# A change to a kernel

A Trainium2 kernel in Tile for eight cores. Each change is traced through the code before it is run; then its result is given, and at the end why.

## The inputs

From the reference program:

~~~python
kernel_name = 'mk_vit_tower_postln_d1_tok_img1024_r4_8a078d'
~~~

The reference program's inputs, by name, type and shape, before any split over the cores:

~~~text
x: bfloat16 [16, 3, 96, 96]
L0_tok_W: bfloat16 [768, 256]
L0_attn_ln1_g: bfloat16 [256]
L0_attn_ln1_b: bfloat16 [256]
L0_attn_Wqkv: bfloat16 [256, 768]
L0_attn_bqkv: bfloat16 [768]
L0_attn_Wo: bfloat16 [256, 256]
L0_attn_bo: bfloat16 [256]
L0_attn_ln2_g: bfloat16 [256]
L0_attn_ln2_b: bfloat16 [256]
L0_attn_W1: bfloat16 [256, 1024]
L0_attn_b1: bfloat16 [1024]
L0_attn_W2: bfloat16 [1024, 256]
L0_attn_b2: bfloat16 [256]
L0_ffn_W1: bfloat16 [8, 256, 1024]
L0_ffn_b1: bfloat16 [8, 1024]
L0_ffn_W2: bfloat16 [8, 1024, 256]
L0_ffn_b2: bfloat16 [8, 256]
L0_ffn_Wr: bfloat16 [256, 8]
L0_ffn_br: bfloat16 [8]
~~~

## The kernel

This version passes the check below.

~~~python
import numpy as np
import ml_dtypes
from concourse import bass, mybir
from concourse.libnrt import PhysicalAddress, get_dma_mask_from_physical, logical_to_physical_core_id
from concourse.masks import make_identity
BF = mybir.dt.bfloat16
F32 = mybir.dt.float32
U32 = mybir.dt.uint32
ACT = mybir.ActivationFunctionType
ALU = mybir.AluOpType
AX = mybir.AxisListType
EPS = 1e-5
GRP = [list(range(8))]
_PHYS = [logical_to_physical_core_id(lg, 0, trn_type="TRN2") for lg in range(128)]
PARTNER = {_PHYS[lg]: _PHYS[lg ^ 1] for lg in range(128)}
NEG = -1e30
def input_shard_spec():
    return {"x": (("core_a", "core_b", "hbm"), None, None, None)}
CL = {}
def _consts():
    parts = []
    off = 0
    def add(name, a):
        nonlocal off
        full = np.zeros((128, a.shape[1]), np.float32)
        full[: a.shape[0]] = a
        CL[name] = (off, a.shape[1])
        off += a.shape[1]
        parts.append(full)
    t = np.arange(72)
    n = t % 36
    b = t // 36
    p = np.arange(128)
    d = p % 16
    inv = 1.0 / 10000.0 ** (np.arange(0, 16, 2, dtype=np.float64) / 16)
    ang = n[None, :] * inv[d % 8][:, None]
    add("cos", np.cos(ang))
    add("sin", np.sin(ang) * np.where(d < 8, -1.0, 1.0)[:, None])
    add("hm8", p[:, None] // 16 == np.arange(8)[None, :])
    k36 = np.arange(36)
    add("mS", np.where(k36[None, :] <= n[:, None], 0.0, NEG))
    add("mT", np.where((b[:, None] == b[None, :]) & (n[:, None] <= n[None, :]), 0.0, NEG))
    ip = np.zeros((72, 128))
    ip[t, b * 64 + n] = 1
    add("ip", ip)
    d36 = np.zeros((128, 36))
    for bb in range(2):
        d36[bb * 64 + k36, k36] = -1
    add("d36", d36)
    add("bs", p[:, None] // 64 == np.arange(2)[None, :])
    CL["split"] = off
    add("io8", np.tile(np.arange(8), (128, 1)))
    add("one", np.ones((128, 1)))
    sl = np.arange(256)
    add("ers", np.tile((sl % 32) * 8 + sl // 32, (128, 1)))
    add("e40", np.tile((32 + np.arange(40)) * 8, (128, 1)))
    add("u8", (t[:, None] < t[None, :]) * 8.0)
    CL["blk"] = off
    add("blk0", (np.arange(4)[:, None] == np.arange(128)[None, :] // 32) * 1.0)
    CL["perm"] = off
    for hb in range(2):
        add(f"perm{hb}", np.tile(np.arange(8) ^ (4 * hb), (128, 1)))
    return np.concatenate(parts, axis=1).astype(ml_dtypes.bfloat16)
def kernel(tc, ins, outs):
    nc = tc.nc
    V, G, A, T, SY = nc.vector, nc.gpsimd, nc.scalar, nc.tensor, nc.sync
    out = outs[0]
    cdat = _consts()
    cdram = nc.inline_tensor(cdat, name="cst")
    from contextlib import ExitStack
    ET = mybir.EngineType
    with ExitStack() as es:
        es.enter_context(tc.manual_schedule(engines={ET.PE, ET.Activation, ET.DVE}))
        wp = es.enter_context(tc.tile_pool(name="wp", bufs=1))
        oall = wp.tile([72, 8, 256], BF, name="oall")
        zt = wp.tile([128, 512], BF, name="zt")
        V.memset(zt[:], 0.0)
        V.memset(oall[:], 0.0)
        yd = wp.tile([128, 2, 2, 128], BF, name="yd")
        zrecv = wp.tile([128, 256], BF, name="zrecv")
        cc = es.enter_context(
            tc.collective(replica_groups=GRP, shared_outs=[oall[:], yd[:], zrecv[:]], sems=3)
        )
        s1, s2, s3 = cc.sems
        def to_partner(dst, src, sem):
            n_eng = 0
            for arm in tc.SwitchCoreId([ET.Pool], n=128):
                phys = PARTNER[arm.pa.phys]
                pa = PhysicalAddress.from_phys(phys)
                mask = get_dma_mask_from_physical(arm.pa.phys, phys)
                n_eng = bin(mask).count("1")
                cc.remote_dma(dst, src, remote_sem=sem, pid=pa.pnc, routing_id=pa.rid, dma_engine_mask=mask)
            cc.wait_inc(sem, n_eng, acquire=[dst])
        xr = wp.tile([96, 6, 96], BF, name="xr")
        wt = wp.tile([96, 8, 256], BF, name="wt")
        idt = wp.tile([128, 128], BF, name="idt")
        make_identity(nc, idt[:])
        cst = wp.tile([128, CL["blk"]], BF, name="cst_sb")
        blk = wp.tile([128, 128], BF, name="blk")
        perm = wp.tile([72, 8], BF, name="perm")
        G.memset(blk[:], 0.0)
        wq = wp.tile([128, 2, 768], BF, name="wq")
        wo = wp.tile([128, 2, 256], BF, name="wo")
        w1 = wp.tile([128, 2, 1024], BF, name="w1")
        w2 = wp.tile([128, 8, 256], BF, name="w2")
        e1 = wp.tile([128, 8, 1024], BF, name="e1")
        e2 = wp.tile([128, 4, 8, 256], BF, name="e2")
        f1 = wp.tile([128, 2, 1024], BF, name="f1")
        f2 = wp.tile([128, 8, 256], BF, name="f2")
        b1t = wp.tile([128, 4, 128], BF, name="b1t")
        b2t = wp.tile([128, 256], BF, name="b2t")
        fb1 = wp.tile([8, 128], BF, name="fb1")
        fb2 = wp.tile([1, 256], BF, name="fb2")
        G.memset(b1t[:], 0.0)
        G.memset(b2t[:], 0.0)
        wr = wp.tile([128, 2, 8], BF, name="wr")
        rwa_ = wp.tile([128, 640], F32, name="rwa")
        rwb_ = wp.tile([128, 512], F32, name="rwb")
        V.memset(rwa_[:], 0.0)
        G.memset(rwb_[:], 0.0)
        rwa, rwb = rwa_[:].bitcast(BF), rwb_[:].bitcast(BF)
        RA = {"L0_attn_bqkv": 0, "L0_attn_ln1_g": 1, "L0_attn_ln1_b": 2}
        RB = {"L0_attn_bo": 0, "L0_attn_ln2_g": 1, "L0_attn_ln2_b": 2, "L0_attn_b1": 3, "L0_attn_b2": 4,
              "L0_ffn_br": 7}
        def C(nm, p=128):
            if nm == "I":
                return idt[0:p, :]
            o, w = CL[nm]
            return cst[0:p, o : o + w]
        def sel(i, n):
            return C("I")[:, i : i + 1].to_broadcast([128, n])
        def ld(eng, dst, src):
            eng.dma_start(out=dst, in_=src)
        def lr(eng, rw, i, key):
            src = ins[key]
            n = src.shape[-1]
            ld(eng, rw[i : i + 1, 0:n], src[0:1, :] if len(src.shape) == 2 else src[:].unsqueeze(0))
        sp = es.enter_context(tc.tile_pool(name="sp", bufs=1))
        ebase = sp.tile([72, 8], F32, name="ebase")
        epst = sp.tile([72, 1], F32, name="epst")
        G.memset(epst[:], EPS)
        G.memset(ebase[:], float(np.e))
        v17 = sp.tile([72, 16, 17], BF, name="v17")
        G.memset(v17[:], 1.0)
        qbf = sp.tile([128, 1216], BF, name="qbf")
        G.memset(qbf[:, 1152:1216], 0.0)
        split = CL["split"]
        for q_ in range(6):
            ld((SY, A)[q_ % 2], xr[q_ * 16 : q_ * 16 + 16], ins["x"][q_ // 3, q_ % 3].rearrange("(g p) w -> p g w", p=16))
        A.preload_act_table_set("natural_log_exp_and_others")
        ld(SY, wt[:], ins["L0_tok_W"].rearrange("(i q) h -> q i h", q=96))
        ld(SY, wq[:], ins["L0_attn_Wqkv"].rearrange("(k p) n -> p k n", p=128))
        pid = SY.partition_id()
        half = pid % 2
        for k_ in ("L0_attn_ln1_g", "L0_attn_ln1_b"):
            lr(SY, rwa, RA[k_], k_)
        ld(SY, cst[:, 0:split], cdram[:, 0:split])
        lr(SY, rwa, 0, "L0_attn_bqkv")
        ld(SY, w1[:], ins["L0_attn_W1"].rearrange("(k p) n -> p k n", p=128))
        ld(SY, wo[:], ins["L0_attn_Wo"].rearrange("(k p) n -> p k n", p=128))
        def rows(*ks):
            for k_ in ks:
                lr(SY, rwb, RB[k_], k_)
        def ew1(j):
            ld(SY, e1[:, 2 * j : 2 * j + 2, :], ins["L0_ffn_W1"][bass.ds(half * 4 + j, 1)].rearrange("e (k p) n -> p (e k) n", p=128))
        rows("L0_attn_ln2_g", "L0_attn_ln2_b")
        ld(SY, w2[:], ins["L0_attn_W2"].rearrange("(k p) n -> p k n", p=128))
        rows("L0_attn_bo", "L0_attn_b2")
        ew1(0)
        rows("L0_attn_b1", "L0_ffn_br")
        ew1(1)
        ld(SY, wr[:], ins["L0_ffn_Wr"].rearrange("(k p) n -> p k n", p=128))
        ld(SY, cst[0:72, split:], cdram[0:72, split : CL["blk"]])
        ew1(2)
        ld(SY, perm[:], cdram[0:72, bass.ds(half * 8 + CL["perm"], 8)])
        ld(SY, blk[0:4], cdram[0:4, CL["blk"] : CL["perm"]])
        ew1(3)
        ld(SY, b1t[0:8], ins["L0_ffn_b1"][bass.ds(half * 4, 4)].rearrange("e (f p) -> f e p", p=128))
        ld(SY, b2t[0:4], ins["L0_ffn_b2"][bass.ds(half * 4, 4), :])
        for j in range(4):
            ld(SY, e2[:, j], ins["L0_ffn_W2"][bass.ds(half * 4 + j, 1)].rearrange("e (f p) n -> p (e f) n", p=128))
        wsw = wp.tile([128, 2, 512], BF, name="wsw")
        sv = wq[:, :, 0:512].rearrange("p k (h x e) -> p k h x e", x=2, e=8)
        dv = wsw[:].rearrange("p k (h x e) -> p k h x e", x=2, e=8)
        for k in range(2):
            for x in range(2):
                G.tensor_copy(out=dv[:, k, :, x, :], in_=sv[:, k, :, 1 - x, :])
        bsv = rwa[0:1, 0:512].rearrange("p (h x e) -> p h x e", x=2, e=8)
        bdv = rwa[0:1, 768:1280].rearrange("p (h x e) -> p h x e", x=2, e=8)
        for x in range(2):
            G.tensor_copy(out=bdv[:, :, x, :], in_=bsv[:, :, 1 - x, :])
        hm_ = sp.tile([128, 8, 72], BF, name="hm_")
        G.tensor_copy(out=hm_[:], in_=C("hm8").unsqueeze(2).to_broadcast([128, 8, 72]))
        d36x = sp.tile([128, 36, 8], BF, name="d36x")
        G.tensor_copy(out=d36x[:], in_=C("d36").unsqueeze(2).to_broadcast([128, 36, 8]))
        ph1 = es.enter_context(ExitStack())
        px = ph1.enter_context(tc.psum_pool(name="px", bufs=1))
        ph2 = ExitStack()
        junk = ph2.enter_context(tc.psum_pool(name="pj", bufs=1)).tile([128, 512], F32, name="junk")
        jt = [junk]
        def warm(*ns):
            for n in ns:
                T.matmul(jt[0][:, 0:n], zt[:, 0:128], zt[:, 0:n], start=True, stop=True, skip_group_check=True)
        pools = [ph2.enter_context(tc.psum_pool(name="pp", bufs=5))]
        def ps(nm, shape, dt=F32):
            return pools[0].tile(shape, dt, name=nm, tag="ps")
        def lnorm(i, xin, o, table=None):
            st = sp.tile([72, 6], F32, name=f"st{i}")
            mv = sp.tile([72, 2], F32, name=f"mv{i}")
            ve = sp.tile([72, 1], F32, name=f"ve{i}")
            rs = sp.tile([72, 1], F32, name=f"rs{i}")
            V.bn_stats(out=st[:], in_=xin)
            V.bn_aggr(out=mv[:], in_=st[:])
            A.activation(out=ve[:], in_=mv[:, 1:2], func=ACT.Ln, bias=epst[:])
            A.activation(out=rs[:], in_=ve[:], func=ACT.Exp, scale=-0.5)
            if table:
                A.preload_act_table_set(table)
            V.tensor_scalar(out=o, in0=xin, scalar1=mv[:, 0:1], scalar2=rs[:], op0=ALU.subtract, op1=ALU.mult)
        def transpose2(i, src, between=0):
            pt = [ps(f"pt{i}{k}", [128, 72], BF) for k in range(2)]
            for k in range(2):
                if k and between:
                    warm(between)
                T.transpose(pt[k][:], src[:, k * 128 : k * 128 + 128], C("I", 72)[:, 0:72])
            return pt
        warm(*[512] * 9)
        xp = sp.tile([96, 16, 36], BF, name="xp")
        xsrc = xr[:].rearrange("p g (x w) -> p w g x", w=16)
        xdst = xp[:].rearrange("p w (g x) -> p w g x", g=6)
        V.tensor_copy(out=xdst[:, 0:9], in_=xsrc[:, 0:9])
        A.activation(out=xdst[:, 9:16], in_=xsrc[:, 9:16], func=ACT.Copy)
        xpf = xp[:].rearrange("p w s -> p (w s)")
        S = sp.tile([96, 2, 288], BF, name="S")
        for hf in range(2):
            pt = ps(f"ptx{hf}", [96, 3, 96], BF)
            for j in range(3):
                c0 = j * 192 + hf * 96
                T.transpose(pt[:, j, :], xpf[:, c0 : c0 + 96], C("I", 96)[:, 0:96])
            dst = S[:, hf, :].rearrange("p (r j) -> p j r", j=3)
            if hf == 0:
                V.tensor_copy(out=dst, in_=pt[:])
            else:
                A.activation(out=dst, in_=pt[:], func=ACT.Copy)
        X1f = px.tile([128, 512], F32, name="X1")
        X3f = px.tile([128, 512], F32, name="X3")
        X1, X3 = X1f[0:72, 0:256], X3f[0:72, 0:256]
        warm(512, 256)
        def embed(dst, src, start, stop, ks=(0, 2, 4, 6, 1, 3, 5, 7)):
            for i in ks:
                lhs = src[:, i % 2, :].rearrange("p (n i) -> p i n", i=4)[:, i // 2, :]
                T.matmul(dst, lhs, wt[:, i, :], start=(start and i == 0), stop=(stop and i == 7), skip_group_check=True)
        embed(X1, S, True, True)
        cp1 = ps("cp1", [128, 4])
        cols1 = sp.tile([128, 4], F32, name="cols1")
        n1 = sp.tile([72, 256], BF, name="n1")
        lnorm(1, X1, n1[:])
        embed(X3, S, True, False)
        embed(X3, S, False, False, (0, 2, 4, 6))
        for i in range(2):
            for k in range(2):
                T.matmul(cp1[:, 2 * i + k : 2 * i + k + 1], rwa[:, k * 128 : k * 128 + 128], sel(i + 1, 1), start=True, stop=True)
        embed(X3, S, False, False, (1, 3, 5, 7))
        qk = ps("qk", [128, 4, 72])
        sw = ps("sw", [128, 4, 72])
        pt1 = transpose2(1, n1)
        for dst, o in ((qk, 0), (sw, 768)):
            for c in range(4):
                T.matmul(dst[:, c], rwa[:, o + c * 128 : o + c * 128 + 128], sel(0, 72), start=(c == 0), stop=False, skip_group_check=True)
        V.tensor_copy(out=cols1[:], in_=cp1[:])
        nT = sp.tile([128, 2, 72], BF, name="nT")
        V.tensor_scalar(out=nT[:, 0], in0=pt1[0][:], scalar1=cols1[:, 0:1], scalar2=cols1[:, 2:3], op0=ALU.mult, op1=ALU.add)
        A.activation(out=nT[:, 1], in_=pt1[1][:], func=ACT.Identity, scale=cols1[:, 1:2], bias=cols1[:, 3:4])
        for dst, swap in ((qk, False), (sw, True)):
            for c in range(4):
                for k in range(2):
                    T.matmul(dst[:, c], (wsw if swap else wq)[:, k, c * 128 : c * 128 + 128], nT[:, k], start=False, stop=(k == 1), skip_group_check=True)
        vps = ps("vps", [72, 256])
        T.matmul(vps[:], sel(0, 72), rwa[:, 512:768], start=True, stop=False)
        for k in range(2):
            T.matmul(vps[:], nT[:, k], wq[:, k, 512:768], start=False, stop=(k == 1))
        t1 = sp.tile([128, 4, 72], BF, name="t1")
        t2 = sp.tile([128, 4, 72], BF, name="t2")
        r = sp.tile([128, 4, 72], BF, name="r")
        cosb = C("cos").unsqueeze(1).to_broadcast([128, 4, 72])
        sinb = C("sin").unsqueeze(1).to_broadcast([128, 4, 72])
        V.tensor_tensor(out=t1[:], in0=qk[:], in1=cosb, op=ALU.mult)
        V.tensor_tensor(out=t2[:], in0=sw[:], in1=sinb, op=ALU.mult)
        V.tensor_tensor(out=r[:], in0=t1[:], in1=t2[:], op=ALU.add)
        A.activation(out=v17[:, :, 0:16], in_=vps[:].rearrange("p (h d) -> p h d", d=16), func=ACT.Copy)
        qb = qbf[:, 0:1152].rearrange("p (c h t) -> p c h t", c=2, h=8)
        hm = hm_[:]
        for c in range(2):
            V.tensor_tensor(out=qb[:, c], in0=r[:, c].unsqueeze(1).to_broadcast([128, 8, 72]), in1=hm, op=ALU.mult)
        m = sp.tile([128, 16], BF, name="m")
        md = sp.tile([128, 2, 36, 8], BF, name="md")
        scs = []
        for c in range(2):
            sc = ps(f"sc{c}", [128, 8, 36])
            scs.append(sc)
            T.matmul(sc[:], C("ip", 72), C("mS", 72).unsqueeze(1).to_broadcast([72, 8, 36]), start=True, stop=False,
                     skip_group_check=True)
        sTs = [ps(f"sT{g}", [72, 2, 4, 36]) for g in range(4)]
        def sT_mask(g):
            T.matmul(sTs[g][:], C("I", 72)[:, 0:72], C("mT", 72).rearrange("p (b q) -> p b q", b=2).unsqueeze(2).to_broadcast([72, 2, 4, 36]),
                     start=True, stop=False, skip_group_check=True)
        def sT_main(g):
            T.matmul(sTs[g][:], r[:, 2 + g // 2, :],
                     qb[:, g // 2, (g % 2) * 4 : (g % 2) * 4 + 4, :].rearrange("p h (b q) -> p b h q", b=2),
                     start=False, stop=False, skip_group_check=True)
        for g in range(3):
            sT_mask(g)
        warm(256, 256)
        for c in range(2):
            sc = scs[c]
            for hh in range(8):
                for b in range(2):
                    q0 = (c * 8 + hh) * 72 + b * 36
                    T.matmul(sc[b * 64 : b * 64 + 64, hh, :], qbf[:, q0 : q0 + 64],
                             r[:, 2 + c, b * 36 : b * 36 + 36], start=False, stop=True, skip_group_check=True)
            V.tensor_reduce(out=m[:, c * 8 : c * 8 + 8], in_=sc[:], axis=AX.X, op=ALU.max)
            V.tensor_tensor(out=md[:, c], in0=d36x[:], in1=m[:, c * 8 : c * 8 + 8].unsqueeze(1).to_broadcast([128, 36, 8]), op=ALU.mult)
        for g in range(3):
            sT_main(g)
        sT_mask(3)
        sT_main(3)
        pT = sp.tile([72, 16, 72], BF, name="pT")
        for g in range(4):
            for b in range(2):
                T.matmul(sTs[g][:, b], C("bs")[:, b : b + 1].to_broadcast([128, 72]), md[:, g // 2, :, (g % 2) * 4 : (g % 2) * 4 + 4].rearrange("p j h -> p h j"), start=False, stop=True, skip_group_check=True)
            if g == 1:
                T.matmul(X1, sel(0, 72), rwb[:, 0:256], start=False, stop=False, skip_group_check=True)
            A.activation(out=pT[:, g * 4 : g * 4 + 4].rearrange("p h (b q) -> p b h q", b=2), in_=sTs[g][:], func=ACT.Exp, scale=0.25)
        on = sp.tile([72, 256], BF, name="on")
        for c in range(2):
            ops_ = ps(f"ops{c}", [72, 8, 17])
            for hh in range(8):
                T.matmul(ops_[:, hh, :], pT[:, c * 8 + hh, :], v17[:, c * 8 + hh, :], start=True, stop=True)
            T.matmul(X3, sel(4 * c, 72), rwb[:, 0:256], start=False, stop=False, skip_group_check=True)
            rz = sp.tile([72, 8], F32, name=f"rz{c}")
            V.reciprocal(out=rz[:], in_=ops_[:, :, 16])
            V.tensor_tensor(out=on[:, c * 128 : c * 128 + 128].rearrange("p (h d) -> p h d", d=16), in0=ops_[:, :, 0:16],
                            in1=rz[:].unsqueeze(2).to_broadcast([72, 8, 16]), op=ALU.mult)
        cp2 = ps("cp2", [128, 4])
        cols2 = sp.tile([128, 4], F32, name="cols2")
        lst = [(1, 0), (1, 1), (2, 0), (2, 1)]
        for i, (ri, k) in enumerate(lst):
            T.matmul(cp2[:, i : i + 1], rwb[:, k * 128 : k * 128 + 128], sel(ri, 1), start=True, stop=True)
        V.tensor_copy(out=cols2[:], in_=cp2[:])
        ph2.close()
        pb = ph1.enter_context(tc.psum_pool(name="pb", bufs=1, reuse_waits="tile"))
        hps = [pb.tile([128, 8, 64], F32, name=f"hps{g}") for g in range(4)]
        pools[0] = ph1.enter_context(tc.psum_pool(name="pc", bufs=2, reuse_waits="tile"))
        jt[0] = hps[3][:].rearrange("p f s -> p (f s)")
        pto = transpose2(2, on, 512)
        oT = sp.tile([128, 2, 72], BF, name="oT")
        V.tensor_copy(out=oT[:, 0], in_=pto[0][:])
        A.activation(out=oT[:, 1], in_=pto[1][:], func=ACT.Copy)
        for k in range(2):
            T.matmul(X1, oT[:, k], wo[:, k, :], start=False, stop=(k == 1), skip_group_check=True)
        for k in range(2):
            T.matmul(X3, oT[:, k], wo[:, k, :], start=False, stop=False, skip_group_check=True)
        def bias_h(g):
            T.matmul(hps[g][:], b1t[:, g, :], C("I")[:, 0:8].unsqueeze(2).to_broadcast([128, 8, 64]),
                     start=True, stop=False, skip_group_check=True)
        warm(512, 512, 512, 512)
        gps = [hps[g][:].rearrange("p f s -> p (f s)")[:, 0:144].rearrange("p (f t) -> p f t", f=2) for g in range(4)]
        for f in range(8):
            T.matmul(gps[f // 2][:, f % 2], rwb[:, f * 128 : f * 128 + 128], sel(3, 72), start=(f % 2 == 0), stop=False, skip_group_check=True)
        n2 = sp.tile([72, 256], BF, name="n2")
        lnorm(2, X1, n2[:], "gelu_and_others")
        pt2 = transpose2(3, n2)
        mT = sp.tile([128, 2, 72], BF, name="mT")
        V.tensor_scalar(out=mT[:, 0], in0=pt2[0][:], scalar1=cols2[:, 0:1], scalar2=cols2[:, 2:3], op0=ALU.mult, op1=ALU.add)
        V.tensor_scalar(out=mT[:, 1], in0=pt2[1][:], scalar1=cols2[:, 1:2], scalar2=cols2[:, 3:4], op0=ALU.mult, op1=ALU.add)
        gT = sp.tile([128, 8, 72], BF, name="gT")
        def w2a(g):
            for f in (2 * g, 2 * g + 1):
                T.matmul(X3, gT[:, f], w2[:, f, :], start=False, stop=(f == 7), skip_group_check=True)
        for f in range(8):
            T.matmul(gps[f // 2][:, f % 2], w1[:, 0, f * 128 : f * 128 + 128], mT[:, 0], start=False, stop=False, skip_group_check=True)
        for g in range(4):
            for f in (2 * g, 2 * g + 1):
                T.matmul(gps[g][:, f % 2], w1[:, 1, f * 128 : f * 128 + 128], mT[:, 1], start=False, stop=True, skip_group_check=True)
            A.activation(out=gT[:, g * 2 : g * 2 + 2], in_=gps[g], func=ACT.Gelu)
        for g in range(4):
            w2a(g)
        A.preload_act_table_set("natural_log_exp_and_others")
        yb = sp.tile([72, 256], BF, name="yb")
        lnorm(3, X3, yb[:], "gelu_and_others")
        for g in range(4):
            bias_h(g)
        jt[0] = X1f[:]
        warm(512, 512, 512)
        pt3 = ps("pt3", [128, 2, 72], BF)
        for k in range(2):
            T.transpose(pt3[:, k, :], yb[:, k * 128 : k * 128 + 128], C("I", 72)[:, 0:72])
        yT = sp.tile([128, 2, 72], BF, name="yT")
        V.tensor_copy(out=yT[:], in_=pt3[:])
        lps = ps("lps", [72, 8])
        T.matmul(lps[:], sel(7, 72), rwb[:, 0:8], start=True, stop=False)
        warm(512, 256)
        for k in range(2):
            T.matmul(lps[:], yT[:, k], wr[:, k, :], start=False, stop=(k == 1))
        mx = sp.tile([72, 8], F32, name="mx")
        ix = sp.tile([72, 8], U32, name="ix")
        V.max(out=mx[:], in_=lps[:])
        V.max_index(out=ix[:], in_max=mx[:], in_values=lps[:])
        oh = sp.tile([72, 8], BF, name="oh")
        V.tensor_tensor(out=oh[:], in0=perm[:], in1=ix[:, 0:1].to_broadcast([72, 8]), op=ALU.is_equal)
        ld_ = sp.tile([72, 8], F32, name="ld_")
        V.tensor_scalar(out=ld_[:], in0=lps[:], scalar1=mx[:, 0:1], scalar2=None, op0=ALU.subtract)
        ex = sp.tile([72, 8], F32, name="ex")
        rps = ps("rps", [72, 8])
        T.matmul(rps[:], C("I", 72)[:, 0:72], C("io8", 72), start=True, stop=False)
        warm(512, 512, 256)
        T.matmul(rps[:], C("u8", 72), oh[:], start=False, stop=True)
        op_ = ps("op_", [128, 8])
        T.matmul(op_[:], C("one", 72)[:, 0:1].to_broadcast([72, 128]), oh[:], start=True, stop=True)
        sj = sp.tile([72, 8], F32, name="sj")
        sl = sp.tile([72, 1], F32, name="sl")
        V.tensor_tensor_reduce(out=sj[:], in0=oh[:], in1=rps[:], scale=1.0, scalar=0.0, op0=ALU.mult, op1=ALU.add, accum_out=sl[:])
        warm(512, 512)
        P = sp.tile([72, 256], BF, name="P")
        V.tensor_scalar(out=P[:], in0=C("ers", 72), scalar1=sl[:, 0:1], scalar2=None, op0=ALU.is_equal)
        zbk = [X1f, X3f]
        hfl = [hps[g][:].rearrange("p f s -> p (f s)") for g in range(2)]
        zps = [(X1f[:, 0:128], hfl[0][:, 0:128]), (X3f[:, 0:128], hfl[1][:, 0:128])]
        gt = sp.tile([72, 1], F32, name="gt")
        ysend = sp.tile([128, 2, 128], BF, name="ysend")
        gE = sp.tile([128, 4, 8, 64], BF, name="gE")
        zs = sp.tile([128, 2, 256], BF, name="zs")
        Pg = sp.tile([72, 256], BF, name="Pg")
        PgT = sp.tile([128, 2, 72], BF, name="PgT")
        keys = sp.tile([1, 8], F32, name="keys")
        kmx = sp.tile([1, 8], F32, name="kmx")
        kix = sp.tile([1, 8], U32, name="kix")
        top = sp.tile([1, 8], mybir.dt.int32, name="top")
        gix = sp.tile([1, 8], mybir.dt.int32, name="gix")
        def bias_z(g):
            for h in range(2):
                T.matmul(zps[g][h], blk[:], b2t[:, 128 * h : 128 * h + 128], start=True, stop=False, skip_group_check=True)
        def w1mm(j):
            for f in range(8):
                for k in range(2):
                    T.matmul(hps[j][:, f].rearrange("p (s n) -> p s n", s=2), e1[:, 2 * j + k, f * 128 : f * 128 + 128],
                             yd[:, :, k, j * 32 : j * 32 + 32], start=False, stop=(k == 1), skip_group_check=True)
        def w2mm(g):
            for h in range(2):
                cs = slice(128 * h, 128 * h + 128)
                for f in range(8):
                    for j in range(4):
                        T.matmul(zps[g][h][32 * j : 32 * j + 32, :], gE[:, j, f, 32 * g : 32 * g + 32], e2[:, j, f, cs],
                                 start=False, stop=(f == 7), skip_group_check=True)
                V.tensor_copy(out=zs[:, g, cs], in_=zps[g][h])
        dps = []
        for k in range(2):
            dps.append(zbk[k][:, 0:256])
            T.matmul(dps[k], yb[:, k * 128 : k * 128 + 128], P[:], start=True, stop=True)
        jt[0] = ps("junk2", [128, 512])[:]
        warm(512, 512, 512, 512, 512)
        V.tensor_copy(out=ysend[:, 0], in_=dps[0][:, 128:256])
        A.activation(out=ysend[:, 1], in_=dps[1][:, 128:256], func=ACT.Copy)
        to_partner(yd[:, 1], ysend[:], s1)
        V.tensor_copy(out=yd[:, 0, 0], in_=dps[0][:, 0:128])
        A.activation(out=yd[:, 0, 1], in_=dps[1][:, 0:128], func=ACT.Copy)
        G.tensor_tensor(out=ex[:], in0=ebase[:], in1=ld_[:], op=ALU.pow)
        V.scalar_tensor_tensor(out=keys[:], in0=op_[0:1], scalar=8.0, in1=perm[0:1], op0=ALU.mult, op1=ALU.add)
        V.max(out=kmx[:], in_=keys[:])
        V.tensor_copy(out=top[:], in_=kmx[:])
        V.max_index(out=kix[:], in_max=kmx[:], in_values=keys[:])
        V.tensor_scalar(out=gix[:], in0=top[:], scalar1=7, scalar2=None, op0=ALU.bitwise_and)
        es_ = sp.tile([72, 1], F32, name="es_")
        V.tensor_reduce(out=es_[:], in_=ex[:], axis=AX.X, op=ALU.add)
        V.reciprocal(out=gt[:], in_=es_[:])
        V.tensor_scalar(out=Pg[:], in0=P[:], scalar1=gt[:], scalar2=None, op0=ALU.mult)
        for j in range(4):
            w1mm(j)
            if j < 3:
                A.activation(out=gE[:, j], in_=hps[j][:], func=ACT.Gelu)
            else:
                for g in (1, 0):
                    A.activation(out=gE[:, j, :, 32 * g : 32 * g + 32], in_=hps[j][:, :, 32 * g : 32 * g + 32], func=ACT.Gelu)
        for g in range(2):
            bias_z(1 - g)
        ptp = ps("ptp", [128, 2, 72], BF)
        for g in range(2):
            T.transpose(ptp[:, g, :], Pg[:, g * 128 : g * 128 + 128], C("I", 72)[:, 0:72])
        V.tensor_copy(out=PgT[:], in_=ptp[:])
        fps = ps("fps", [72, 256])
        spare = ps("spare", [128, 512])
        T.matmul(fps[:], C("I", 72)[:, 0:72], yb[:], start=True, stop=False, skip_group_check=True)
        topv = nc.values_load(top[0:1, 0:1], engines=[ET.PE, ET.Activation, ET.DVE], min_val=0, max_val=583,
                              skip_runtime_bounds_check_because="the value is only compared")
        w2mm(1)
        to_partner(zrecv[:], zs[:, 1], s2)
        sv_, sp_, sa_, sd_ = (tc.alloc_semaphore(n) for n in ("ovf_v", "ovf_p", "ovf_a", "ovf_d"))
        sle = sp.tile([72, 1], F32, name="sle")
        P2 = sp.tile([72, 40], BF, name="P2")
        Pg2 = sp.tile([72, 40], BF, name="Pg2")
        yd2 = sp.tile([128, 2, 40], BF, name="yd2")
        gE2 = sp.tile([128, 8, 40], BF, name="gE2")
        zs2 = sp.tile([40, 256], BF, name="zs2")
        PgT2 = sp.tile([40, 72], BF, name="PgT2")
        ob = sp.tile([72, 256], BF, name="ob")
        def last(tag):
            A.preload_act_table_set("natural_log_exp_and_others")
            w2mm(0)
            T.matmul(fps[:], PgT[:, 0, :], zs[:, 0], start=False, stop=False, skip_group_check=True)
            T.matmul(fps[:], PgT[:, 1, :], zrecv[:], start=False, stop=True, skip_group_check=True)
            lnorm(tag, fps[:], ob[:])
        with tc.If(topv <= 263, preferred_fallthrough_block=True) as cmp:
            last(4)
        with cmp.Else():
            evs = [nc.values_load(kix[0:1, r : r + 1], engines=[ET.DVE], min_val=0, max_val=7) for r in range(2)]
            gvs = [nc.values_load(gix[0:1, r : r + 1], engines=[ET.Activation], min_val=0, max_val=7) for r in range(2)]
            with tc.tile_critical(name="ovf", sync_engine=ET.PE):
                cnt = {"v": 0, "p": 0, "a": 0, "d": 0}
                sems = {"v": sv_, "p": sp_, "a": sa_, "d": sd_}
                def done(k, inst, by=1):
                    inst.then_inc(sems[k], by)
                    cnt[k] += by
                def wait(eng, k):
                    eng.wait_ge(sems[k], cnt[k])
                pj = spare[:].bitcast(BF)
                hp2 = spare[:, 0:320].rearrange("p (f s) -> p f s", f=8)
                for r in range(2):
                    ev, gv = evs[r], gvs[r]
                    if r:
                        wait(A, "p")
                    for dst, src in (
                        (f1[:], ins["L0_ffn_W1"][bass.ds(gv, 1)].rearrange("e (k p) n -> p (e k) n", p=128)),
                        (f2[:], ins["L0_ffn_W2"][bass.ds(gv, 1)].rearrange("e (f p) n -> p (e f) n", p=128)),
                        (fb1[:], ins["L0_ffn_b1"][bass.ds(gv, 1)].rearrange("e (f p) -> (e f) p", p=128)),
                        (fb2[:], ins["L0_ffn_b2"][bass.ds(gv, 1), :]),
                    ):
                        done("d", A.dma_start(out=dst, in_=src), 16)
                    done("v", V.tensor_tensor(out=sle[:], in0=sl[:], in1=C("io8", 72)[:, bass.ds(ev, 1)], op=ALU.subtract))
                    wait(V, "v")
                    done("v", V.tensor_scalar(out=P2[:], in0=C("e40", 72), scalar1=sle[:], scalar2=None, op0=ALU.is_equal))
                    wait(V, "v")
                    done("v", V.tensor_scalar(out=Pg2[:], in0=P2[:], scalar1=gt[:], scalar2=None, op0=ALU.mult))
                    wait(T, "v")
                    for k in range(2):
                        i_ = T.matmul(spare[:, k * 40 : k * 40 + 40], yb[:, k * 128 : k * 128 + 128], P2[:], start=True, stop=True,
                                      skip_group_check=True)
                    done("p", i_)
                    wait(V, "p")
                    done("v", V.tensor_copy(out=yd2[:].rearrange("p k s -> p (k s)"), in_=spare[:, 0:80]))
                    wait(T, "v")
                    done("p", T.transpose(pj[0:40, 0:72], Pg2[:], C("I", 72)[:, 0:72]))
                    wait(V, "p")
                    done("v", V.tensor_copy(out=PgT2[:], in_=pj[0:40, 0:72]))
                    wait(T, "v")
                    wait(T, "d")
                    T.matmul(hp2, fb1[:], C("I", 8)[:, 0:8].unsqueeze(2).to_broadcast([8, 8, 40]),
                             start=True, stop=False, skip_group_check=True)
                    for f in range(8):
                        for k in range(2):
                            i_ = T.matmul(hp2[:, f], f1[:, k, f * 128 : f * 128 + 128],
                                          yd2[:, k], start=False, stop=(k == 1), skip_group_check=True)
                    done("p", i_)
                    wait(A, "p")
                    done("a", A.activation(out=gE2[:], in_=hp2, func=ACT.Gelu))
                    wait(T, "a")
                    wait(T, "v")
                    T.matmul(spare[0:40, 0:256], C("one", 1)[:, 0:1].to_broadcast([1, 40]), fb2[:], start=True, stop=False,
                             skip_group_check=True)
                    for f in range(8):
                        i_ = T.matmul(spare[0:40, 0:256], gE2[:, f], f2[:, f, :], start=False,
                                      stop=(f == 7), skip_group_check=True)
                    done("p", i_)
                    wait(V, "p")
                    done("v", V.tensor_copy(out=zs2[:], in_=spare[0:40, 0:256]))
                    wait(T, "v")
                    done("p", T.matmul(fps[:], PgT2[:], zs2[:], start=False, stop=False, skip_group_check=True))
                    wait(V, "p")
            last(5)
        for arm in tc.SwitchCoreId([ET.Pool]):
            rank = arm.logical % 8
            peers = [logical_to_physical_core_id(arm.logical - rank + r, arm.node_id_4, trn_type="TRN2") for r in range(8)]
            pa = PhysicalAddress.from_phys(peers[0], node_id=arm.node_id_4)
            masks = [get_dma_mask_from_physical(p_, peers[0]) for p_ in peers]
            cc.remote_dma(oall[:, rank, :], ob[:], remote_sem=s3, pid=pa.pnc, routing_id=pa.rid, dma_engine_mask=masks[rank])
            if rank == 0:
                cc.wait_inc(s3, sum(bin(m_).count("1") for m_ in masks), acquire=[oall[:]])
        SY.dma_start(out=out.rearrange("b n d -> (b n) d").rearrange("(r t) d -> t r d", t=72), in_=oall[:])
~~~

## The check

Each version is built for the chip and then run in the instruction-level simulator with its race detector on. The run must end, and the outputs must be finite and agree with the reference within bounds. A version can fail by a data race, a semaphore race, a deadlock, NaN or inf, wrong values, a read of memory that it has not written, or a refusal by the build. The simulator fills memory that was never written with NaN and refuses most reads of bytes that still belong to an earlier tile. Tile gives a tile its slot at its first write; tiles of one tag take their slots in the order in which the code first writes them, while other ready work may be reordered; a deadlock over slots is found when the kernel is built. The race detector takes semaphore waits and drains, with what follows from them, as order. Queue order serves between TensorE's matmuls and transposes, except in the row-tile case below; on another engine it does not order a compute instruction's write after an earlier compute instruction's read, whatever the distance. It also counts as data races, when nothing orders them, two engines on one PSUM bank and 32-partition quadrant, reads included; two matmuls from different row tiles of one tiling mode into one bank and quadrant; and two Pool instructions in which different Q7 cores both read or both write the same 16 partitions, the cores being counted from each operand's start partition. A wait on an engine's compute instruction covers its earlier compute instructions. Most reads of SBUF or PSUM bytes last written under another tensor's name are refused, padding included.

## Change 1, to the kernel above

~~~diff
--- before.py
+++ after.py
@@ -36,7 +36,7 @@
     ang = n[None, :] * inv[d % 8][:, None]
     add("cos", np.cos(ang))
     add("sin", np.sin(ang) * np.where(d < 8, -1.0, 1.0)[:, None])
-    add("hm8", p[:, None] // 16 == np.arange(8)[None, :])
+    add("hm2", p[:, None] // 16 % 2 == np.arange(2)[None, :])
     k36 = np.arange(36)
     add("mS", np.where(k36[None, :] <= n[:, None], 0.0, NEG))
     add("mT", np.where((b[:, None] == b[None, :]) & (n[:, None] <= n[None, :]), 0.0, NEG))
@@ -142,8 +142,8 @@
         G.memset(ebase[:], float(np.e))
         v17 = sp.tile([72, 16, 17], BF, name="v17")
         G.memset(v17[:], 1.0)
-        qbf = sp.tile([128, 1216], BF, name="qbf")
-        G.memset(qbf[:, 1152:1216], 0.0)
+        qbf = sp.tile([128, 352], BF, name="qbf")
+        G.memset(qbf[:, 288:352], 0.0)
         split = CL["split"]
         for q_ in range(6):
             ld((SY, A)[q_ % 2], xr[q_ * 16 : q_ * 16 + 16], ins["x"][q_ // 3, q_ % 3].rearrange("(g p) w -> p g w", p=16))
@@ -189,8 +189,8 @@
         bdv = rwa[0:1, 768:1280].rearrange("p (h x e) -> p h x e", x=2, e=8)
         for x in range(2):
             G.tensor_copy(out=bdv[:, :, x, :], in_=bsv[:, :, 1 - x, :])
-        hm_ = sp.tile([128, 8, 72], BF, name="hm_")
-        G.tensor_copy(out=hm_[:], in_=C("hm8").unsqueeze(2).to_broadcast([128, 8, 72]))
+        hm_ = sp.tile([128, 2, 144], BF, name="hm_")
+        G.tensor_copy(out=hm_[:], in_=C("hm2").unsqueeze(2).to_broadcast([128, 2, 144]))
         d36x = sp.tile([128, 36, 8], BF, name="d36x")
         G.tensor_copy(out=d36x[:], in_=C("d36").unsqueeze(2).to_broadcast([128, 36, 8]))
         ph1 = es.enter_context(ExitStack())
@@ -287,10 +287,9 @@
         V.tensor_tensor(out=t2[:], in0=sw[:], in1=sinb, op=ALU.mult)
         V.tensor_tensor(out=r[:], in0=t1[:], in1=t2[:], op=ALU.add)
         A.activation(out=v17[:, :, 0:16], in_=vps[:].rearrange("p (h d) -> p h d", d=16), func=ACT.Copy)
-        qb = qbf[:, 0:1152].rearrange("p (c h t) -> p c h t", c=2, h=8)
-        hm = hm_[:]
-        for c in range(2):
-            V.tensor_tensor(out=qb[:, c], in0=r[:, c].unsqueeze(1).to_broadcast([128, 8, 72]), in1=hm, op=ALU.mult)
+        V.tensor_tensor(out=qbf[:, 0:288].rearrange("p (x t) -> p x t", x=2),
+                        in0=r[:, 0:2].rearrange("p c t -> p (c t)").unsqueeze(1).to_broadcast([128, 2, 144]), in1=hm_[:], op=ALU.mult)
+        qb = qbf[:, 0:288].rearrange("p (x c b q) -> p c b x q", x=2, c=2, b=2)
         m = sp.tile([128, 16], BF, name="m")
         md = sp.tile([128, 2, 36, 8], BF, name="md")
         scs = []
@@ -304,9 +303,10 @@
             T.matmul(sTs[g][:], C("I", 72)[:, 0:72], C("mT", 72).rearrange("p (b q) -> p b q", b=2).unsqueeze(2).to_broadcast([72, 2, 4, 36]),
                      start=True, stop=False, skip_group_check=True)
         def sT_main(g):
-            T.matmul(sTs[g][:], r[:, 2 + g // 2, :],
-                     qb[:, g // 2, (g % 2) * 4 : (g % 2) * 4 + 4, :].rearrange("p h (b q) -> p b h q", b=2),
-                     start=False, stop=False, skip_group_check=True)
+            for i in range(2):
+                p0 = (g % 2) * 64 + i * 32
+                T.matmul(sTs[g][:, :, 2 * i : 2 * i + 2], r[p0 : p0 + 32, 2 + g // 2, :], qb[p0 : p0 + 32, g // 2],
+                         start=False, stop=False, skip_group_check=True)
         for g in range(3):
             sT_mask(g)
         warm(256, 256)
@@ -314,9 +314,10 @@
             sc = scs[c]
             for hh in range(8):
                 for b in range(2):
-                    q0 = (c * 8 + hh) * 72 + b * 36
-                    T.matmul(sc[b * 64 : b * 64 + 64, hh, :], qbf[:, q0 : q0 + 64],
-                             r[:, 2 + c, b * 36 : b * 36 + 36], start=False, stop=True, skip_group_check=True)
+                    q0 = (hh % 2) * 144 + c * 72 + b * 36
+                    p0 = hh // 2 * 32
+                    T.matmul(sc[b * 64 : b * 64 + 64, hh, :], qbf[p0 : p0 + 32, q0 : q0 + 64],
+                             r[p0 : p0 + 32, 2 + c, b * 36 : b * 36 + 36], start=False, stop=True, skip_group_check=True)
             V.tensor_reduce(out=m[:, c * 8 : c * 8 + 8], in_=sc[:], axis=AX.X, op=ALU.max)
             V.tensor_tensor(out=md[:, c], in0=d36x[:], in1=m[:, c * 8 : c * 8 + 8].unsqueeze(1).to_broadcast([128, 36, 8]), op=ALU.mult)
         for g in range(3):
~~~

### Trace

1. The hunks, in order.
   - Constants: `hm8` (8 columns) becomes `hm2` (2 columns), so later `cst` offsets drop by 6.
   - `qbf` shrinks from 1216 to 352 columns, and its Pool memset moves to 288:352.
   - `hm_` becomes `[128, 2, 144]`, filled on Pool from `hm2`.
   - The masked-q build becomes one VectorE multiply, and `qb` becomes a `p c b x q` view.
   - `sT_main` becomes two matmuls on 32 partitions, into column slices of `sTs[g]`.
   - The score loop uses 32-partition slices starting at `p0 = hh // 2 * 32`, into `sc`.
   - No semaphore, pool tag or PSUM tile changes.

2. Constants. Does anything still name `hm8`, or use a fixed offset? `C` reads `CL[nm]`, and `CL["split"]`, `CL["blk"]` and `CL["perm"]` are taken from `off` as it grows. The only use of the old name was the `hm_` copy, which now reads `C("hm2")`. `hm2` lies before `split`, so `ld(SY, cst[:, 0:split], ...)` writes it. The mask `p // 16 % 2 == x` is 1 for the even or odd head of each 32-partition pair. This closes.

3. `hm_` copy. `C("hm2")` is [128, 2], unsqueezed to [128, 2, 1] and broadcast to [128, 2, 144]. The output is the same shape, both operands lie in SBUF, and Pool may read and write both. The VectorE reader follows through a Tile dependency. This closes.

4. Masked q. `r[:, 0:2]` is two dense blocks of 72, so `p (c t)` gives 144. The broadcast in0 is [128, 2, 144], in1 is `hm_`, and the output `qbf[:, 0:288]` is viewed as [128, 2, 144]. Element (x, c, t) lands at x·144 + c·72 + t. Shapes agree, and both SBUF inputs start at partition 0. The `qb` view splits 288 as 2·2·2·36, which matches x, c, b, q. This closes.

5. Can the 64-column stationary slice leave written bytes? `q0 = (hh % 2) * 144 + c * 72 + b * 36`.
   - First: hh=0, c=0, b=0 gives 0:64.
   - Middle: hh=2, c=1, b=1 gives 108:172. Columns 144..171 belong to x=1 and are written and finite.
   - Last: hh=7, c=1, b=1 gives 252:316. Columns 288..315 are the zero memset.

   The tile ends at 352. Rows 36..63 of each half hold surplus scores. `d36` is 0 there, since only `bb * 64 + k36` is set, so finite surplus is multiplied away. No unwritten read arises.

6. Is the arithmetic preserved? Head hh occupies partitions 16·hh to 16·hh+15, since `hm8` selected `p // 16`. Its pair starts at 32·(hh//2), and x = hh % 2 selects its half. Partitions outside the pair contributed zero before, so contracting over 32 partitions gives the same score. For `sT_main`, g=1, i=1 gives p0=96, heads 6 and 7, and output slots 2:4 of group heads 4..7. g=2, i=0 gives p0=0, column block 2+1=3 of `r`, and `qb[..., 1]`. The moving operand is [32, 2, 2, 36] and the output `sTs[g][:, :, 2*i : 2*i+2]` is [72, 2, 2, 36]. Values and shapes agree.

7. Are the operands legal? Both matmul inputs start at the same partition, 0, 32, 64 or 96. Outputs of the score matmuls start at 0 or 64 with 64 columns, and `sTs` outputs start at 0. The Trainium skill's TensorE page takes the row tile from where the inputs start in SBUF and allows those four starts. The dtypes are unchanged, and no refusal shows.

8. What does that placement do to ordering? The old matmuls contracted over all 128 partitions, so every write came from the full row range. Now the row tile is set by p0. For c=0 the issue order in `sc0` is:
   - hh=0, b=0: rows 0..31, output partitions 0..63, columns 0..35.
   - hh=0, b=1: rows 0..31, output partitions 64..127.
   - hh=1, b=0 and b=1: rows 0..31 again, columns 36..71.
   - hh=2, b=0: rows 32..63, output partitions 0..63, columns 72..107.
   - hh=2, b=1: rows 32..63, output partitions 64..127.
   - hh=7, b=1: rows 96..127, output partitions 64..127, columns 252..287.

   `sc0` is [128, 8, 36] in fp32, 1152 bytes per partition, so it sits in one 2 KiB bank. hh=1, b=0 and hh=2, b=0 both write quadrants 0 and 1 of that bank, from row tiles 0 and 32. Both are 32-row by 64-column tiles, the same tiling mode.

9. Do disjoint columns make that safe? The Trainium skill's PSUM page says that different row tiles may not access the same bank at the same time and that software has to synchronize them. It reports TensorE writes from two row tiles of one mode into one bank and quadrant raising the collision error, or giving silently wrong sums for very narrow outputs. The unit is bank by quadrant, so disjoint columns do not help. The suspicion stays open.

10. Does anything order the pair? Between hh=1 and hh=2 the loop issues only `T.matmul` calls:
    `T.matmul(sc[b * 64 : b * 64 + 64, hh, :], qbf[p0 : p0 + 32, q0 : q0 + 64], ...)`.
    No other engine's instruction separates them, so no semaphore round trip passes through one. `V.tensor_reduce` comes after all sixteen. Both inputs, `qbf` and `r`, were ready before hh=0, so no fresh data wait falls between the heads. Tile gives two TensorE instructions queue order only, and the check accepts queue order except across row tiles. `manual_schedule` keeps the PE order and adds no wait. The pair is unordered.

11. Could the one intervening matmul, hh=1, b=1, serve as separation? It writes partitions 64..127 from row tile 0 and waits for nothing. It is itself unordered with hh=2, b=1, which writes the same two quadrants from row tile 32. So each half of `sc0` has such a pair, and it recurs at hh=3/4 and hh=5/6, then in `sc1`.

12. `sT_main` repeats the fault. For g=0, i=0 uses rows 0..31 and i=1 rows 32..63. Both write partitions 0..71 of `sTs[0]`, [72, 2, 4, 36] in fp32, 1152 bytes and one bank. For g=1 the starts are 64 and 96. The two calls are back to back with nothing between.

13. Other places. The mask matmuls (`ip`/`mS`, `I`/`mT`) contract over 72 partitions, so they belong to another mode. They still write each bank first with `start=True`, and the new matmuls keep `start=False`, so accumulation is unchanged. The later `bs` matmuls over 128 partitions are unchanged too. SBUF use falls, since `qbf` loses 864 columns and `hm_` 288.

14. Weighing. Indexing, masking, shapes and written bytes all hold, so values alone would agree. The first fault met is in the score loop at c=0, from hh=1 to hh=2: matmuls from row tiles 0 and 32 into the same bank and quadrants with only queue order between them. It is present on every schedule, because PE order is fixed and no wait exists. The `sTs` pairs follow later. The forecast is a data race of the PSUM bank kind.

Verdict before the run: it fails with a data race (chance of passing: 4 in 100).

### Result

The version failed with a data race.

~~~text
concourse.bass_interp.WorkerRaceCondition: Worker process crashed during simulation: 1 (exit code 1), 2 (exit code 1), 3 (exit code 1), 4 (exit code 1), 5 (exit code 1), 6 (exit code 1), 7 (exit code 1), 8 (exit code 1)
Worker 1 raised bass_rust.PsumBankConflict: PSUM bank conflict (core 0): PE WRITE(sc0_323) and the earlier PE WRITE(sc0_323) both use PSUM bank 4, partitions 0-31, and nothing orders them: the earlier instruction is PE instruction #168 and engine PE is only synchronized with PE instructions through #148. PSUM collision: two Tensor Engine matmuls from different row tiles (stationary operands at SBUF partitions 0 and 32, tiling mode 32x64) write the same PSUM bank quadrant (partitions 0-63 and 0-63) without ordering. The PE array runs different row tiles of one tiling mode concurrently; on trn2  [cut]
Prior Instruction I-338 :  PE Matmult out=[dt.float32@sc0_323_set+36:[[288, 64], [1, 36]]] in=[dt.bfloat16@r_315_set+144:[[288, 32], [1, 36]], dt.bfloat16@qbf_147_set+144:[[352, 32], [1, 64]]] start_tensor_calc=False stop_tensor_calc=True tile_size=(32, 64) tile_position=(0, 0) ldweights=False  layer=timed_kernel
Current Instruction I-340 :  PE Matmult out=[dt.float32@sc0_323_set+72:[[288, 64], [1, 36]]] in=[dt.bfloat16@r_315_set+9360:[[288, 32], [1, 36]], dt.bfloat16@qbf_147_set+11264:[[352, 32], [1, 64]]] start_tensor_calc=False stop_tensor_calc=True tile_size=(32, 64) tile_position=(32, 0) ldweights=False  layer=timed_kernel
Prior Instruction Traceback:
File "kernel.py", line 319, in kernel
T.matmul(sc[b * 64 : b * 64 + 64, hh, :], qbf[p0 : p0 + 32, q0 : q0 + 64],
Current Instruction Traceback:
File "kernel.py", line 319, in tile_own
~~~

## Trying a fix

Steps 8 to 10 found it: I-338 (hh=1, b=0, row tile 0) and I-340 (hh=2, b=0, row tile 32) write bank 4 of `sc0` unordered. Step 12's `sTs` pairs share the slip. Both need one bank per row tile, so tiles are keyed by head pair.

~~~diff
--- before.py
+++ after.py
@@ -294,8 +294,8 @@
         md = sp.tile([128, 2, 36, 8], BF, name="md")
         scs = []
-        for c in range(2):
-            sc = ps(f"sc{c}", [128, 8, 36])
+        for g in range(4):
+            sc = ps(f"sc{g}", [128, 4, 36])
             scs.append(sc)
-            T.matmul(sc[:], C("ip", 72), C("mS", 72).unsqueeze(1).to_broadcast([72, 8, 36]), start=True, stop=False,
+            T.matmul(sc[:], C("ip", 72), C("mS", 72).unsqueeze(1).to_broadcast([72, 4, 36]), start=True, stop=False,
                      skip_group_check=True)
         sTs = [ps(f"sT{g}", [72, 2, 4, 36]) for g in range(4)]
@@ -304,25 +304,26 @@
                      start=True, stop=False, skip_group_check=True)
         def sT_main(g):
-            for i in range(2):
-                p0 = (g % 2) * 64 + i * 32
-                T.matmul(sTs[g][:, :, 2 * i : 2 * i + 2], r[p0 : p0 + 32, 2 + g // 2, :], qb[p0 : p0 + 32, g // 2],
+            p0 = g * 32
+            for c in range(2):
+                T.matmul(sTs[g][:, :, 2 * c : 2 * c + 2], r[p0 : p0 + 32, 2 + c, :], qb[p0 : p0 + 32, c],
                          start=False, stop=False, skip_group_check=True)
-        for g in range(3):
+        sT_mask(0)
+        warm(256, 256)
+        for g in range(4):
+            sc = scs[g]
+            p0 = g * 32
+            for s in range(4):
+                for b in range(2):
+                    q0 = (s % 2) * 144 + (s // 2) * 72 + b * 36
+                    T.matmul(sc[b * 64 : b * 64 + 64, s, :], qbf[p0 : p0 + 32, q0 : q0 + 64],
+                             r[p0 : p0 + 32, 2 + s // 2, b * 36 : b * 36 + 36], start=False, stop=True, skip_group_check=True)
+            V.tensor_reduce(out=m[:, g * 4 : g * 4 + 4], in_=sc[:], axis=AX.X, op=ALU.max)
+            if g % 2:
+                u = g // 2
+                V.tensor_tensor(out=md[:, u], in0=d36x[:], in1=m[:, u * 8 : u * 8 + 8].unsqueeze(1).to_broadcast([128, 36, 8]), op=ALU.mult)
+        sT_main(0)
+        for g in range(1, 4):
             sT_mask(g)
-        warm(256, 256)
-        for c in range(2):
-            sc = scs[c]
-            for hh in range(8):
-                for b in range(2):
-                    q0 = (hh % 2) * 144 + c * 72 + b * 36
-                    p0 = hh // 2 * 32
-                    T.matmul(sc[b * 64 : b * 64 + 64, hh, :], qbf[p0 : p0 + 32, q0 : q0 + 64],
-                             r[p0 : p0 + 32, 2 + c, b * 36 : b * 36 + 36], start=False, stop=True, skip_group_check=True)
-            V.tensor_reduce(out=m[:, c * 8 : c * 8 + 8], in_=sc[:], axis=AX.X, op=ALU.max)
-            V.tensor_tensor(out=md[:, c], in0=d36x[:], in1=m[:, c * 8 : c * 8 + 8].unsqueeze(1).to_broadcast([128, 36, 8]), op=ALU.mult)
-        for g in range(3):
             sT_main(g)
-        sT_mask(3)
-        sT_main(3)
         pT = sp.tile([72, 16, 72], BF, name="pT")
         for g in range(4):
@@ -336,5 +337,5 @@
             ops_ = ps(f"ops{c}", [72, 8, 17])
             for hh in range(8):
-                T.matmul(ops_[:, hh, :], pT[:, c * 8 + hh, :], v17[:, c * 8 + hh, :], start=True, stop=True)
+                T.matmul(ops_[:, hh, :], pT[:, hh // 2 * 4 + c * 2 + hh % 2, :], v17[:, c * 8 + hh, :], start=True, stop=True)
             T.matmul(X3, sel(4 * c, 72), rwb[:, 0:256], start=False, stop=False, skip_group_check=True)
             rz = sp.tile([72, 8], F32, name=f"rz{c}")
~~~

Every score bank now receives one 32-row tile; a reused slot waits for its readers. Four `sc` tiles and `sT0` fill the five `ps` slots before the scores, and `sT1` to `sT3` follow the maxima. Maxima and `pT` use slots 4·pair + 2·c + x, while `v17` keeps its order. The risks are a slot deadlock, a slip in that permutation, or a hidden clash with the full-array masks; none shows on recounting. Chance of passing: 85 in 100.

The patched version passed the check.

The pass confirms that one row tile per `sc` and `sTs` tile cures the race, with no slot deadlock; it was not run on a chip. "Both need one bank per row tile" is too strong: a wait would serve too. The compact mask stays. Given up: `sT1` and `sT2` now wait for freed `sc` slots, as `sT3` did before, and `ops0` needs all four Exps instead of two. The `sTs` hunk was not tested alone; no other place needs mending.

## Why change 1 failed

Different row tiles of one tiling mode may not write one bank and quadrant unless something other than queue order separates them. The rule is in the message and in the Trainium skill's PSUM page. Before the change the score matmuls contracted over all 128 partitions, so they had a single row position.

A chip would probably be harmed too: that page measured error 1004 for such writes at four or more fp32 columns, and these have 36.

The trace in hindsight. The forecast was right, and steps 8 to 10 decided it. The result settles the doubt left open in step 9: disjoint columns do not excuse the pair. Step 12's second fault, in `sT_main`, was not reached by the failing run, so it is likely but not shown by a run; the patched version lacks it, since both main products of each `sTs[g]` start at `p0 = g * 32`.

To carry over. When a full-height matmul is cut to partition slices, list the stationary start partitions that write each PSUM bank and quadrant. Different row tiles of one tiling mode need separate banks, separate quadrants, or a wait or an explicit drain between them; disjoint columns are not enough.
